# Expert phase: high and low weights in one tensor, second matmul with a 512-wide moving operand into four full PSUM banks, output scaling shared by ScalarE and VectorE

A Trainium2 kernel in raw Bass, reviewed for correctness before it was run.

## The reference

~~~python
import numpy as np
import jax
import jax.numpy as jnp
def _softmax(x, axis=-1):
    return jax.nn.softmax(x, axis=axis)
def _gelu(x):
    return jax.nn.gelu(x, approximate=True)
def _silu(x):
    return jax.nn.silu(x)
def _sigmoid(x):
    return jax.nn.sigmoid(x)
def _layernorm(x, axis=-1, eps=1e-05):
    m = jnp.mean(x, axis=axis, keepdims=True)
    v = jnp.var(x, axis=axis, keepdims=True)
    return (x - m) / jnp.sqrt(v + eps)
def _scatter_add(tgt, idx, src, axis=0):
    return tgt.at[idx].add(src)
def _segment_sum(src, seg, n):
    return jax.ops.segment_sum(src, seg, n)
kernel_name = 'mk_macaron_d1_jaxref_r4_401141'
def setup_inputs(seed: int=0):
    np.random.seed(seed)
    _w = jnp.asarray
    def _L0_attn_setup():
        import jax, jax.numpy as jnp
        import numpy as np
        B, L, D, H = (2, 512, 256, 16)
        d = D // H
        key = jax.random.key(seed)
        ks = jax.random.split(key, 6)
        X = jax.random.normal(ks[0], (B, L, D), dtype=jnp.float32)
        scale = 0.02
        Wq = scale * jax.random.normal(ks[1], (D, D), dtype=jnp.float32)
        Wk = scale * jax.random.normal(ks[2], (D, D), dtype=jnp.float32)
        Wv = scale * jax.random.normal(ks[3], (D, D), dtype=jnp.float32)
        Wc = scale * jax.random.normal(ks[4], (D, D), dtype=jnp.float32)
        Ltri = scale * jax.random.normal(ks[5], (H, d, d), dtype=jnp.float32)
        return {'X': X, 'Wq': Wq, 'Wk': Wk, 'Wv': Wv, 'Wc': Wc, 'Ltri': Ltri}
    _L0_attn_in = _L0_attn_setup()
    def _L0_ffn_setup():
        import math
        import jax, jax.numpy as jnp
        import numpy as np
        TOP_K = 2
        CAP_FACTOR = 1.25
        CLAMP = 10000.0
        key = jax.random.key(seed)
        k1, k2, k3, k4, k5 = jax.random.split(key, 5)
        B, S, D, F, E = (4, 512, 256, 1024, 8)
        std = 0.02
        return {'x': jax.random.normal(k1, (B, S, D), dtype=jnp.float32), 'Wr': jax.random.normal(k2, (D, E), dtype=jnp.float32) * std, 'W1': jax.random.normal(k3, (E, D, F), dtype=jnp.float32) * std, 'W3': jax.random.normal(k4, (E, D, F), dtype=jnp.float32) * std, 'W2': jax.random.normal(k5, (E, F, D), dtype=jnp.float32) * std}
    _L0_ffn_in = _L0_ffn_setup()
    _d = {'L0_attn_X': _L0_attn_in['X'], 'L0_attn_Wq': _L0_attn_in['Wq'], 'L0_attn_Wk': _L0_attn_in['Wk'], 'L0_attn_Wv': _L0_attn_in['Wv'], 'L0_attn_Wc': _L0_attn_in['Wc'], 'L0_attn_Ltri': _L0_attn_in['Ltri'], 'L0_ffn_Wr': _L0_ffn_in['Wr'], 'L0_ffn_W1': _L0_ffn_in['W1'], 'L0_ffn_W3': _L0_ffn_in['W3'], 'L0_ffn_W2': _L0_ffn_in['W2']}
    _x0 = _d['L0_attn_X']
    _d['L0_attn_X'] = jax.random.normal(jax.random.fold_in(jax.random.key(seed), 1), (4, 2048, 256), dtype=_x0.dtype)
    del _x0
    return _d
def reference(L0_attn_X, L0_attn_Wq, L0_attn_Wk, L0_attn_Wv, L0_attn_Wc, L0_attn_Ltri, L0_ffn_Wr, L0_ffn_W1, L0_ffn_W3, L0_ffn_W2):
    def _L0_attn_ref(X, Wq, Wk, Wv, Wc, Ltri):
        import jax, jax.numpy as jnp
        import numpy as np
        B, L, D, H = (2, 512, 256, 16)
        d = D // H
        Bsz, Lq, Dm = X.shape
        Q = (X @ Wq.T).reshape(Bsz, Lq, H, d)
        K = (X @ Wk.T).reshape(Bsz, Lq, H, d)
        V = (X @ Wv.T).reshape(Bsz, Lq, H, d)
        KV = jnp.einsum('blhd,blhe->blhde', K, V)
        KVc = jnp.cumsum(KV, axis=1)
        Y = jnp.einsum('blhd,blhde->blhe', Q, KVc)
        mask = jnp.tril(jnp.ones((1, d, d), dtype=X.dtype))
        Lm = Ltri * mask
        Bm = Lm @ jnp.swapaxes(Lm, -2, -1)
        Y = jnp.einsum('hed,blhd->blhe', Bm, Y)
        Y = Y.reshape(Bsz, Lq, Dm)
        return Y @ Wc.T
    def _L0_ffn_ref(x, Wr, W1, W3, W2):
        import math
        import jax, jax.numpy as jnp
        import numpy as np
        TOP_K = 2
        CAP_FACTOR = 1.25
        CLAMP = 10000.0
        B, S, D = x.shape
        E = Wr.shape[1]
        K = TOP_K
        T = B * S
        cap = max(1, math.ceil(T * K * CAP_FACTOR / E))
        xf = x.reshape(T, D)
        logits = jnp.clip(xf @ Wr, -CLAMP, CLAMP)
        top_v, top_i = jax.lax.top_k(logits, K)
        m = jnp.max(top_v, axis=-1, keepdims=True)
        expv = jnp.exp(top_v - m)
        top_p = expv / (jnp.sum(expv, axis=-1, keepdims=True) + 1e-12)
        Sp = T * K
        experts = top_i.reshape(Sp)
        weights = top_p.reshape(Sp)
        tokens = jnp.repeat(jnp.arange(T), K)
        oh = experts[:, None] == jnp.arange(E)[None, :]
        pos = jnp.sum(jnp.cumsum(oh.astype(jnp.int32), axis=0) * oh, axis=-1) - 1
        kept = pos < cap
        pos_safe = jnp.where(kept, pos, cap)
        xe = jnp.zeros((E, cap + 1, D), x.dtype).at[experts, pos_safe].set(xf[tokens])[:, :cap]
        h = jax.nn.silu(jnp.einsum('ecd,edf->ecf', xe, W1)) * jnp.einsum('ecd,edf->ecf', xe, W3)
        ye = jnp.einsum('ecf,efd->ecd', h, W2)
        yp = ye[experts, jnp.minimum(pos_safe, cap - 1)]
        wk = weights * kept.astype(weights.dtype)
        out = jnp.zeros((T, D), x.dtype).at[tokens].add(wk[:, None] * yp)
        return out.reshape(B, S, D)
    x = L0_attn_X
    x = x + 0.5 * _L0_ffn_ref(_layernorm(x, axis=-1), L0_ffn_Wr, L0_ffn_W1, L0_ffn_W3, L0_ffn_W2)
    x = x + _L0_attn_ref(_layernorm(x, axis=-1), L0_attn_Wq, L0_attn_Wk, L0_attn_Wv, L0_attn_Wc, L0_attn_Ltri)
    x = x + 0.5 * _L0_ffn_ref(_layernorm(x, axis=-1), L0_ffn_Wr, L0_ffn_W1, L0_ffn_W3, L0_ffn_W2)
    return x
_drawn_inputs = setup_inputs
def setup_inputs(seed=0):
    import zlib
    import numpy as np
    out = dict(_drawn_inputs(seed))
    spreads = {}
    factors = {'L0_attn_Wq': 3.036,
     'L0_attn_Wk': 2.973,
     'L0_attn_Wv': 3.026,
     'L0_attn_Wc': 2.998,
     'L0_attn_Ltri': 4.086,
     'L0_ffn_Wr': 12.063,
     'L0_ffn_W1': 3.937,
     'L0_ffn_W3': 3.898,
     'L0_ffn_W2': 3.884}
    for name, (base, spread) in spreads.items():
        noise = np.random.default_rng([zlib.crc32(name.encode()), seed]).standard_normal(out[name].shape)
        drawn = base * np.exp(spread * noise) if base else spread * noise
        out[name] = jnp.asarray(drawn.astype(out[name].dtype))
    for name, factor in factors.items():
        out[name] = (out[name] * factor).astype(out[name].dtype)
    return out
~~~

## The kernel before

This version passed the check below.

Parts that the change does not touch are left out, as marked.

~~~python
from contextlib import ExitStack
import concourse.bass as bass
from concourse import mybir
F32 = mybir.dt.float32
F32R = mybir.dt.float32r
BF16 = mybir.dt.bfloat16
I32 = mybir.dt.int32
U32 = mybir.dt.uint32
ALU = mybir.AluOpType
ACT = mybir.ActivationFunctionType
AX_X = mybir.AxisListType.X
P = 128
T = 4 * 2048
D = 256
KD = D // P
E = 8
TOPK = 2
F = 1024
KF = F // P
CAP = -(-T * TOPK * 5 // (4 * E))
H = 16
HD = D // H
HH = P // HD
BIG, SMALL = 4, 3
UPE = CAP // P
MIN_UNITS, GAP = 13, 15
MAX_BIG, MAX_SMALL, MAX_TILES = 3, 4, 6
TAIL = 2 * BIG
SLOTS = E * CAP
WCOLS = KD * 2 * F + KF * D
W2AT = KD * 2 * F
PIECES = 12
PIECE = WCOLS // PIECES
NR = 8
GR = T // (NR * P)
WEIGHTS = [range(2 * i, 2 * i + 2) for i in range(PIECES // 2)] + [()]
ROWS = T + (BIG + 1) * P
SCOLS = SLOTS // P
EPS = 1e-5
CLAMP = 10000.0
DROPPED = 1.0e6
MIDDLE = T // 2
RSQRT_SEED = float(0x5F3759DF)
WV = D + E
DX = D + E
MG = 8
NCH = T // P
CB = 2048 // P
MGS = NCH // MG
COUNT, TAB = 4, 7
PAIR = 2 * HD
# ... lines 52 to 55 left out
def wait_alone(eng, sem, value, passed):
    eng.wait_ge(sem, value)
    eng.sem_inc(passed, 1)
def mm3(pe, out, a, b, first, last):
    pe.matmul(out, a[0], b[0], start=first, stop=False)
    pe.matmul(out, a[0], b[1], start=False, stop=False)
    return pe.matmul(out, a[1], b[0], start=False, stop=last)
class Memory:
    def __init__(self, nc, ctx, prefix):
        self.nc, self.ctx, self.prefix = nc, ctx, prefix
    def sb(self, name, shape, dt=F32):
        return self.ctx.enter_context(self.nc.sbuf_tensor(self.prefix + name, shape, dt))
    def ps(self, name):
        return self.ctx.enter_context(self.nc.psum_tensor(self.prefix + name, [P, 512], F32))
    def sem(self, name):
        return self.ctx.enter_context(self.nc.semaphore(self.prefix + name))
# ... lines 72 to 84 left out
class Norm:
# ... lines 86 to 103 left out
    def moments(self, dve, done):
        self.deviation(dve)
        dve.scalar_tensor_tensor(self.shift[:], self.mv[:, :, 0], -1.0, self.rstd[:], ALU.mult, ALU.mult).then_inc(done, 1)
    def scaled(self, act, src, dst, done):
        for c in range(self.n):
# ... lines 109 to 121 left out
class Router:
# ... lines 123 to 191 left out
    def keep_xnT(self, act, g):
        for b in range(self.n // 2):
            act.wait_ge(self.turned, self.n // 2 * g + b + 1)
            bank = self.turn_banks[b % len(self.turn_banks)]
            act.activation(self.xnT[:, :, b * 2 * P:(b + 1) * 2 * P],
                           bank[:].rearrange("p (h t) -> p h t", h=KD), ACT.Copy).then_inc(self.xnT_ready, 1)
    def logits(self, pe, g):
        for c in range(self.n):
# ... lines 200 to 206 left out
    def choose(self, dve, g):
# ... lines 208 to 211 left out
        self.choose_top(dve)
    def choose_scaled(self, dve, raw, rstd):
        n = self.n
        dve.tensor_tensor(self.lg[:], raw, rstd.unsqueeze(2).broadcast_to([P, n, E]), ALU.mult)
# ... lines 216 to 240 left out
    def ranks(self, pe, g):
# ... lines 242 to 248 left out
        pe.matmul(out, self.k.ones[:], self.seen[:].unsqueeze(1).broadcast_to([P, n, E]),
                  start=False, stop=True).then_inc(self.rank_made, 1)
    def place(self, dve, g, b, rows):
        self.place_first(dve, g)
# ... lines 253 to 380 left out
class Setup:
# ... lines 382 to 413 left out
    LOADS = 16 * 7
# ... lines 415 to 458 left out
    def spread_tri(self, dve):
# ... lines 460 to 464 left out
        for a in range(KD):
            dve.tensor_tensor(self.lbd[:, a, :].rearrange("p (h e) -> p h e", e=HD),
                              self.low[:].rearrange("p (h e) -> p h e", e=HD),
                              self.lt[:, a, :].unsqueeze(1).broadcast_to([P, HH, HD]),
                              ALU.mult).then_inc(self.tri_ready, 1)
    def column_means(self, pe):
        pe.wait_ge(self.loads, self.LOADS)
# ... lines 472 to 494 left out
    def keep_heads(self, act):
        act.wait_ge(self.bbd_made, 1)
        act.activation(self.bbd[:], self.pb[:, 0:KD * P].rearrange("p (a n) -> p a n", a=KD),
                       ACT.Copy).then_inc(self.bbd_ready, 1)
        act.wait_ge(self.wcr_made, 1)
        act.activation(self.wc_ext[:, :, D:WV], self.pm[:, 0:KD * E].rearrange("p (a n) -> p a n", a=KD),
                       ACT.Copy).then_inc(self.wcr_ready, 1)
    def fold_heads(self, pe):
        pe.wait_ge(self.bbd_ready, 1)
# ... lines 504 to 507 left out
    def keep_fold(self, act):
        act.wait_ge(self.fold_made, 1)
        for a, bank in enumerate((self.pb, self.pm)):
            act.activation(self.k.fold[:, a, :], bank[:, 0:WV], ACT.Copy)
def piece(t, q):
    return t[:, q * PIECE:(q + 1) * PIECE]
def load_expert(sp, w, e, raw, raw_loaded, n):
    w1, w3, w2 = w
    pick = (lambda t: t[e]) if isinstance(e, int) else (lambda t: t[bass.ds(e, 1)].rearrange("o a b -> (o a) b"))
    for q in range(PIECES):
        wait(sp, raw_loaded[q % 2], 16 * (PIECES // 2 * n + q // 2))
        if q * PIECE < W2AT:
            kk, col = divmod(q * PIECE, 2 * F)
            src = pick(w1 if col < F else w3)[kk * P:(kk + 1) * P, col % F:col % F + PIECE]
            dst = piece(raw, q)
        else:
            row = (q * PIECE - W2AT) // D * P
            src = pick(w2)[row:row + PIECE // D * P, :].rearrange("(k p) d -> p k d", p=P)
            dst = piece(raw, q).rearrange("p (k d) -> p k d", d=D)
        sp.dma_start(dst, src).then_inc(raw_loaded[q % 2], 16)
def wait_raw(eng, raw_loaded, n, q=None):
# ... lines 529 to 533 left out
def route_phase(nc, k, attention, x_in, xn_out, x1_out, out, slot_token, w, slot_a, raw, raw_loaded, tiles_out):
    with ExitStack() as ctx:
        m = Memory(nc, ctx, "r1_")
        xin = [m.sb(f"xin{s}", [P, NR, D]) for s in range(2)]
        xn = [m.sb(f"xn{s}", [P, NR, DX]) for s in range(2)]
        zeros = m.sb("zeros", [P, DX])
        turn_banks = [m.ps(f"turn{i}") for i in range(3)]
        r = Router(m, k, NR, m.ps("rank"), m.ps("table"), turn_banks=turn_banks, lg_bank=m.ps("lg"))
        norm = [Norm(m, f"n{s}", NR) for s in range(2)]
        su = Setup(m, k, attention, m.ps("pb"), m.ps("pm"))
        x_loaded = [m.sem(f"x_loaded{s}") for s in range(2)]
        x_copied = [m.sem(f"x_copied{s}") for s in range(2)]
        xn_stored = [m.sem(f"xn_stored{s}") for s in range(2)]
        w_high = m.sem("w_high")
        w_low = m.sem("w_low")
        n_ready = m.sem("n_ready")
# ... lines 550 to 552 left out
        with nc.Block() as block:
            @block.sync
            def _(sp):
# ... lines 556 to 565 left out
                for g in range(GR):
                    if g + 2 < GR:
                        next_load(g)
                    if g == 1:
                        load_expert(sp, w, 0, raw, raw_loaded, 0)
                    sp.wait_ge(r.gated, g + 1)
                    sp.dma_start(xn_g[g], xn[g % 2][:]).then_inc(xn_stored[g % 2], 16)
                sp.wait_ge(w_low, PIECES)
                load_expert(sp, w, 1, raw, raw_loaded, 1)
                for s in range(2):
                    sp.wait_ge(xn_stored[s], 16 * (GR // 2))
                wait_raw(sp, raw_loaded, 1)
            @block.scalar
            def _(act):
# ... lines 580 to 595 left out
                r.keep_xnT(act, 0)
                for g in range(GR):
                    if g + 1 < GR:
                        copy_x(g + 1)
                        ln(g + 1)
                    r.weigh(act, g)
                    if g + 1 < GR:
                        r.keep_xnT(act, g + 1)
                    if g >= 1:
                        mark(g - 1)
                    if g == 1:
                        su.keep_heads(act)
                    if g >= 1:
                        for q in WEIGHTS[g - 1]:
                            wait_raw(act, raw_loaded, 0, q)
                            act.activation(piece(slot_a[0], q), piece(raw, q), ACT.Copy).then_inc(w_high, 1)
                mark(GR - 1)
                su.keep_fold(act)
                act.wait_ge(cleared, 16 * 3)
                for s in range(2):
                    act.wait_ge(x_copied[s], 16 * (GR // 2))
            @block.vector
            def _(dve):
                def ln(g):
                    dve.wait_ge(x_loaded[g % 2], 16 * (g // 2) + 16)
                    for c in range(NR):
                        norm[g % 2].statistics(dve, xin[g % 2][:, c, :], c)
                    norm[g % 2].moments(dve, n_ready)
                su.numbers(dve)
                dve.tensor_copy(slot_token[:, SCOLS:SCOLS + TAIL], k.spare[:, 0:1].broadcast_to([P, TAIL]))
                dve.memset(zeros[:], 0.0).then_inc(blank, 1)
# ... lines 627 to 638 left out
                    r.pick_cols(dve, g, g % 2, 1, 2)
                    if g == 0:
                        su.center(dve)
                r.tiles(dve, tiles_out)
                dve.wait_ge(r.tabled, GR)
                r.read_table(dve, r.table_bank[:, 0:SCOLS], slot_token)
            @block.gpsimd
            def _(pool):
                su.make_masks(pool)
                pool.wait_ge(su.marks, 1)
                for g in range(GR - 1):
                    r.pick_rows_singly(pool, g, g % 2)
                    if g >= 1:
                        for q in WEIGHTS[g - 1]:
                            pool.wait_ge(w_high, q + 1)
                            pool.tensor_tensor(piece(slot_a[1], q), piece(raw, q), piece(slot_a[0], q).bitcast(F32),
                                               ALU.subtract).then_inc(w_low, 1)
            @block.tensor
            def _(pe):
                pe.wait_ge(su.masks, 1)
                pe.wait_ge(su.wr_loaded, 16)
                r.transposes(pe, 0, xn[0])
                r.logits(pe, 0)
                for g in range(GR):
                    if g + 1 < GR:
                        r.transposes(pe, g + 1, xn[(g + 1) % 2])
                    wait(pe, r.rank_read, g)
                    r.ranks(pe, g)
                    if g + 1 < GR:
                        r.logits(pe, g + 1)
                    if g >= 1:
                        r.tabulate(pe, g - 1, g == 1, False, 2)
                    if g == 0:
                        su.column_means(pe)
                    if g == 1:
                        su.heads(pe)
                su.fold_heads(pe)
                r.count(pe, GR)
                r.tabulate(pe, GR - 1, False, True, 2)
def expert_phase(nc, k, name, xn, acc, slot_token, w, slot_a, raw, raw_loaded, table, loaded):
    with ExitStack() as ctx:
        m = Memory(nc, ctx, name)
        slot_b = [m.sb("wb_hi", [P, WCOLS], F32R), m.sb("wb_lo", [P, WCOLS], F32R)]
        slots = [slot_a, slot_b]
        WIDE = BIG * P
        token = m.sb("token", [P, BIG], I32)
        next_token = m.sb("next_token", [P, BIG], I32)
        next_weight = m.sb("next_weight", [P, BIG])
        held_token = m.sb("held_token", [P, BIG], I32)
        held_weight = m.sb("held_weight", [P, BIG])
        y_token = m.sb("y_token", [P, BIG], I32)
        y_weight = m.sb("y_weight", [P, BIG])
        xrow = m.sb("xrow", [P, BIG, DX])
        xT = [m.sb("xT_hi", [P, KD, WIDE], F32R), m.sb("xT_lo", [P, KD, WIDE], F32R)]
        gate = m.sb("gate", [P, 2, WIDE])
        hid = m.sb("hid", [P, 2, WIDE])
        h = [m.sb("h_hi", [P, KF, WIDE], F32R), m.sb("h_lo", [P, KF, WIDE], F32R)]
        yrow = m.sb("yrow", [P, BIG, D])
        ps1 = [m.ps(f"ps1_{b}") for b in range(2)]
        ps3 = [m.ps(f"ps3_{b}") for b in range(2)]
        psx = m.ctx.enter_context(nc.psum_tensor(name + "psx", [P, KD, WIDE], F32))
        psy = m.ctx.enter_context(nc.psum_tensor(name + "psy", [P, BIG, D], F32))
        token_ready = m.sem("token_ready")
        next_held = m.sem("next_held")
        held = m.sem("held")
        y_meta = m.sem("y_meta")
        x_loaded = m.sem("x_loaded")
        x_turned = m.sem("x_turned")
        x_high = m.sem("x_high")
        x_ready = m.sem("x_ready")
        h_made = m.sem("h_made")
        gated = m.sem("gated")
        hid_ready = m.sem("hid_ready")
        h_high = m.sem("h_high")
        h_ready = m.sem("h_ready")
        y_made = m.sem("y_made")
        y_kept = m.sem("y_kept")
        y_added = m.sem("y_added")
        w_high = m.sem("w_high")
        w_low = m.sem("w_low")
        WORDS = 16 * BIG
        def expert(eng, tile, e, s):
            f = eng.value_load(table.first[0:1, bass.ds(e, 1)], min_val=0, max_val=E * MAX_TILES)
            big = eng.value_load(table.big[0:1, bass.ds(e, 1)], min_val=1, max_val=MAX_BIG)
            small = eng.value_load(table.small[0:1, bass.ds(e, 1)], min_val=1, max_val=MAX_SMALL)
            tile(e, s, SMALL, True, e * UPE, f)
            with eng.Fori(0, big) as t:
                tile(e, s, BIG, False, e * UPE + SMALL + t * BIG, eng.snap(f + 1 + t))
            behind = eng.snap(f + 1 + big)
            at = eng.snap(e * UPE + SMALL + big * BIG)
            with eng.Fori(0, small) as t:
                tile(e, s, SMALL, False, at + t * SMALL, eng.snap(behind + t))
        def experts(eng, tile):
            with eng.Fori(0, E // 2) as i:
                for s in range(2):
                    expert(eng, tile, i * 2 + s, s)
        def total(eng):
            return eng.value_load(table.first[0:1, E:E + 1], min_val=3 * E, max_val=E * MAX_TILES)
        with nc.Block() as block:
            @block.sync
            def _(sp):
                if loaded > 2:
                    load_expert(sp, w, 1, raw, raw_loaded, loaded - 1)
                with sp.Fori(0, E - 2) as e:
                    sp.wait_ge(w_low, PIECES * (e + 2))
                    load_expert(sp, w, e + 2, raw, raw_loaded, e + loaded)
                sp.wait_ge(w_low, PIECES * E)
                load_expert(sp, w, 0, raw, raw_loaded, loaded + E - 2)
                wait_raw(sp, raw_loaded, loaded + E - 2)
            @block.gpsimd
            def _(pool):
                def gather(g):
                    wait_alone(pool, next_held, g + 1, k.passed)
                    for sub in range(BIG):
                        pool.indirect_dma_start(
                            xrow[:, sub, :], None, xn,
                            bass.IndirectOffsetOnAxis(ap=token[:, sub:sub + 1], axis=0),
                            bounds_check=ROWS - 1, oob_is_err=True).then_inc(x_loaded, 16)
                def add(subs):
                    for sub in range(subs):
                        pool.indirect_dma_start(
                            acc, bass.IndirectOffsetOnAxis(ap=y_token[:, sub:sub + 1], axis=0),
                            yrow[:, sub, :], None, bounds_check=ROWS - 1, oob_is_err=True,
                            compute_op=ALU.add).then_inc(y_added, 16)
                def meta(g):
                    pool.wait_ge(y_added, WORDS * g + 16)
                    wait_alone(pool, held, g + 1, k.passed)
                    pool.tensor_copy(y_weight[:], held_weight[:])
                    pool.tensor_copy(y_token[:], held_token[:]).then_inc(y_meta, 1)
                    wait_alone(pool, y_meta, g + 1, k.passed)
                    pool.tensor_copy(held_weight[:], next_weight[:])
                    pool.tensor_copy(held_token[:], next_token[:]).then_inc(held, 1)
                def hold(e, subs, at, g):
                    wait_alone(pool, held, g + 2, k.passed)
                    wait_alone(pool, x_loaded, WORDS * g + WORDS, k.passed)
                    pool.tensor_copy(next_weight[:], xrow[:, :, bass.ds(e + D, 1)].rearrange("p s o -> p (s o)"))
                    if subs < BIG:
                        pool.tensor_copy(next_token[:, subs:BIG], k.spare[:, BIG:BIG + 1])
                    pool.tensor_copy(next_token[:, 0:subs], slot_token[:, bass.ds(at, subs)]).then_inc(next_held, 1)
                def tile(e, s, subs, first, at, g):
                    wait_alone(pool, x_turned, KD * g + KD, k.passed)
                    pool.tensor_copy(token[:], slot_token[:, bass.ds(at, BIG)]).then_inc(token_ready, 1)
                    wait_alone(pool, token_ready, g + 1, k.passed)
                    gather(g)
                    meta(g)
                    hold(e, subs, at, g)
                    wait_alone(pool, y_kept, g + 1, k.passed)
                    add(BIG)
                pool.memset(yrow[:], 0.0)
                pool.memset(held_weight[:], 0.0)
                pool.memset(next_weight[:], 0.0)
                pool.tensor_copy(held_token[:], k.spare[:, 0:BIG])
                pool.tensor_copy(next_token[:], k.spare[:, 0:BIG]).then_inc(next_held, 1)
                pool.tensor_copy(y_token[:], k.spare[:, 0:BIG]).then_inc(held, 1)
                pool.nop().then_inc(y_kept, 2)
                wait_alone(pool, held, 1, k.passed)
                add(1)
# ... lines 796 to 799 left out
                meta(n)
                wait_alone(pool, y_kept, n + 1, k.passed)
                add(BIG)
                pool.wait_ge(y_added, WORDS * n + WORDS + 16)
                wait_alone(pool, held, n + 2, k.passed)
                pool.tensor_copy(y_weight[:], held_weight[:])
                pool.tensor_copy(y_token[:], held_token[:]).then_inc(y_meta, 1)
                wait_alone(pool, y_meta, n + 2, k.passed)
                wait_alone(pool, y_kept, n + 2, k.passed)
                add(SMALL)
                wait_alone(pool, y_added, WORDS * n + WORDS + 16 * SMALL + 16, k.passed)
                wait_alone(pool, x_loaded, WORDS * n + WORDS, k.passed)
            @block.tensor
            def _(pe):
                pe.nop().then_inc(x_turned, KD)
                pe.nop().then_inc(y_made, 1)
                def turn(n_loaded):
                    pe.wait_ge(x_loaded, n_loaded)
                    for half in range(KD):
                        for sub in range(BIG):
                            ins = pe.transpose(psx[:, half, sub * P:(sub + 1) * P],
                                               xrow[:, sub, half * P:(half + 1) * P], k.ident[:])
                        ins.then_inc(x_turned, 1)
                def tile(e, s, subs, first, at, g):
                    hi, lo = slots[s]
                    n = subs * P
                    def wt(at):
                        return hi[:, at:at + P], lo[:, at:at + P]
                    def w2t(f):
                        at = W2AT + f * D
                        return hi[:, at:at + D], lo[:, at:at + D]
                    if first:
                        pe.wait_ge(w_low, PIECES * (e + 1))
                    pe.wait_ge(x_ready, g + 1)
                    for f in range(KF):
                        pe.wait_ge(hid_ready, KF * g + f + 1)
                        for ps, base in ((ps1[f % 2], 0), (ps3[f % 2], F)):
                            for kk in range(KD):
                                ins = mm3(pe, ps[:, 0:n], wt(kk * 2 * F + base + f * P),
                                          (xT[0][:, kk, 0:n], xT[1][:, kk, 0:n]), kk == 0, kk == KD - 1)
                        ins.then_inc(h_made, 1)
                    turn(WORDS * g + 2 * WORDS)
                    pe.wait_ge(y_kept, g + 2)
                    for f in range(KF):
                        pe.wait_ge(h_ready, KF * g + f + 1)
                        for sub in range(subs):
                            own = slice(sub * P, (sub + 1) * P)
                            ins = mm3(pe, psy[:, sub, :], (h[0][:, f, own], h[1][:, f, own]), w2t(f),
                                      f == 0 and sub % 2 == 0, f == KF - 1 and (sub % 2 == 1 or sub == subs - 1))
                    ins.then_inc(y_made, 1)
                turn(WORDS)
                for e in range(E):
                    expert(pe, tile, e, e % 2)
            @block.scalar
            def _(act):
                def high_w(e, s, q):
                    wait_raw(act, raw_loaded, e + loaded - 1, q)
                    act.activation(piece(slots[1 - s][0], q), piece(raw, q), ACT.Copy).then_inc(w_high, 1)
                def high_x(n):
                    for half in range(KD):
                        act.wait_ge(x_turned, n + half)
                        act.activation(xT[0][:, half, :], psx[:, half, :], ACT.Copy).then_inc(x_high, 1)
                def tile(e, s, subs, first, at, g):
                    n = subs * P
                    if first:
                        act.wait_ge(y_made, g + 1)
                    for f in range(KF):
                        act.wait_ge(h_made, KF * g + f + 1)
                        act.wait_ge(hid_ready, KF * g + f + 1)
                        act.activation(gate[:, f % 2, 0:n], ps1[f % 2][:, 0:n], ACT.Silu).then_inc(gated, 1)
                        if first:
                            high_w(e, s, f)
                        act.wait_ge(hid_ready, KF * g + f + 3)
                        act.activation(h[0][:, f, 0:n], hid[:, f % 2, 0:n], ACT.Copy).then_inc(h_high, 1)
                    high_x(KD * g + 2 * KD + 1)
                    if first:
                        for q in range(KF, PIECES):
                            high_w(e, s, q)
                    act.wait_ge(y_made, g + 2)
                    act.wait_ge(y_meta, g + 3)
                    for sub in range(subs):
                        ins = act.activation(yrow[:, sub, :], psy[:, sub, :], ACT.Copy, scale=y_weight[:, sub:sub + 1])
                    ins.then_inc(y_kept, 1)
                high_x(KD + 1)
                experts(act, tile)
            @block.vector
            def _(dve):
                dve.nop().then_inc(hid_ready, 2)
                dve.nop().then_inc(w_low, PIECES)
                def low_w(e, s, q):
                    dve.wait_ge(w_high, PIECES * e + q + 1)
                    dve.tensor_tensor(piece(slots[1 - s][1], q), piece(raw, q), piece(slots[1 - s][0], q).bitcast(F32),
                                      ALU.subtract).then_inc(w_low, 1)
                def low_x(n):
                    for half in range(KD):
                        dve.wait_ge(x_high, n + half)
                        ins = dve.tensor_tensor(xT[1][:, half, :], psx[:, half, :], xT[0][:, half, :].bitcast(F32),
                                                ALU.subtract)
                    ins.then_inc(x_ready, 1)
                def tile(e, s, subs, first, at, g):
                    n = subs * P
                    for f in range(KF):
                        dve.wait_ge(gated, KF * g + f + 1)
                        dve.tensor_tensor(hid[:, f % 2, 0:n], ps3[f % 2][:, 0:n], gate[:, f % 2, 0:n],
                                          ALU.mult).then_inc(hid_ready, 1)
                        dve.wait_ge(h_high, KF * g + f + 1)
                        dve.tensor_tensor(h[1][:, f, 0:n], hid[:, f % 2, 0:n], h[0][:, f, 0:n].bitcast(F32),
                                          ALU.subtract).then_inc(h_ready, 1)
                        if first:
                            low_w(e, s, f)
                    low_x(KD * g + KD + 1)
                    if first:
                        for q in range(KF, PIECES):
                            low_w(e, s, q)
                low_x(1)
                experts(dve, tile)
def middle_phase(nc, k, x1_in, xn_out, x2_out, slot_token, tiles_out):
    with ExitStack() as ctx:
        m = Memory(nc, ctx, "mi_")
        x1 = m.sb("x1", [P, 3, MG, D])
        x2 = m.sb("x2", [P, 2, MG, D])
        xn2 = m.sb("xn2", [P, 2, MG, DX])
        xT = [m.sb(f"xT{b}", [P, KD, P]) for b in range(2)]
        qT = [m.sb(f"qT{b}", [P, KD, P]) for b in range(3)]
        kT = [m.sb(f"kT{b}", [P, KD, P]) for b in range(2)]
        qeo = [m.sb(f"qeo{b}", [P, KD, 2, P]) for b in range(2)]
        vpad = [m.sb(f"vpad{b}", [P, H // 2, 2 * PAIR]) for b in range(3)]
        krow = [m.sb(f"krow{b}", [P, D]) for b in range(2)]
        prob = [m.sb(f"prob{b}", [P, 4, 4, P]) for b in range(2)]
        state = [m.sb(f"state{b}", [P, KD, P]) for b in range(2)]
# ... lines 930 to 935 left out
        sc = m.ctx.enter_context(nc.psum_tensor("mi_sc", [P, 4, 512], F32))
        qk, xv, kv, yo = m.ps("qk"), m.ps("xv"), m.ps("kv"), m.ps("yo")
        r = Router(m, k, MG, xv, xv, rank_at=WV)
        tab = m.sb("tab", [P, SCOLS])
# ... lines 940 to 965 left out
        STEPS = range(-2, NCH + TAB + 1)
        def chunk(n):
            return 0 <= n < NCH
        def states(n):
            return (CB - 1) * (n // CB) + n % CB
        with nc.Block() as block:
            @block.sync
# ... lines 973 to 1100 left out
            def _(act):
                def keep_x(n):
                    act.wait_ge(xt_made, n + 1)
                    act.activation(xT[n % 2][:], xv[:, 0:D].rearrange("p (a t) -> p a t", a=KD),
                                   ACT.Copy).then_inc(xT_ready, 1)
                def keep_k(n):
                    act.wait_ge(qk_made, n + 1)
                    act.activation(kT[n % 2][:], qk[:, D:2 * D].rearrange("p (a t) -> p a t", a=KD),
                                   ACT.Copy).then_inc(k_kept, 1)
                def keep_q(n):
                    q = qk[:, 0:D].rearrange("p (a t) -> p a t", a=KD)
                    act.activation(qeo[n % 2][:, :, 0, :], q, ACT.Copy, scale=k.even[:])
                    act.activation(qeo[n % 2][:, :, 1, :], q, ACT.Copy, scale=k.odd[:])
                    act.activation(qT[n % 3][:], q, ACT.Copy).then_inc(q_kept, 1)
                def keep_v(n):
                    g, c = divmod(n, MG)
# ... lines 1117 to 1120 left out
                    act.activation(v, xv[:, 0:D].rearrange("p (i u e) -> p i u e", u=2, e=HD), ACT.Copy,
                                   scale=rsq[:, g % 2, c:c + 1])
                    act.activation(lgx[:, g % 2, c, :], xv[:, D:WV], ACT.Copy).then_inc(v_kept, 1)
                def keep_y(n):
                    act.wait_ge(y_made, n + 1)
                    act.activation(yT[n % 2][:], yo[:, 0:D].rearrange("p (a t) -> p a t", a=KD),
                                   ACT.Copy).then_inc(yT_ready, 1)
                def keep_krow(n):
                    act.wait_ge(kr_made, n + 1)
                    act.activation(krow[n % 2][:], qk[:, 0:D], ACT.Copy).then_inc(kr_kept, 1)
                def norm_x2(g, c):
                    if c == 0:
# ... lines 1133 to 1159 left out
            def _(dve):
                def mask(n):
                    dve.wait_ge(sc_made, n + 1)
                    wait(dve, y_made, n - 1)
                    for i in range(4):
                        dve.tensor_tensor(prob[n % 2][:, i], sc[:, i, :].rearrange("p (h t) -> p h t", h=4),
                                          k.causal[:].unsqueeze(1).broadcast_to([P, 4, P]),
                                          ALU.mult).then_inc(prob_ready, 1)
                def keep_state(n):
                    if n % CB == CB - 1:
# ... lines 1170 to 1172 left out
                    dve.tensor_tensor(state[(n + 1) % 2][:], kv[:, 0:D].rearrange("p (a t) -> p a t", a=KD),
                                      k.same_head[:].unsqueeze(1).broadcast_to([P, KD, P]),
                                      ALU.mult).then_inc(state_ready, 1)
                def add_out(n):
                    g, c = divmod(n, MG)
# ... lines 1178 to 1184 left out
                    dve.scalar_tensor_tensor(x2[:, g % 2, c, :], yo[:, 0:D], rstd, x1[:, g % 3, c, :],
                                             ALU.mult, ALU.add).then_inc(x2_ready, 1)
                def stats_x1(g, c):
                    if c == 0:
                        dve.wait_ge(x_loaded[g % 3], 16 * (g // 3 + 1))
                    norm1[g % 2].statistics(dve, x1[:, g % 3, c, :], c)
                def moments_x1(g):
                    norm1[g % 2].deviation(dve)
                    dve.tensor_tensor(rsq[:, g % 2, :], norm1[g % 2].rstd[:], norm1[g % 2].rstd[:],
                                      ALU.mult).then_inc(n1_ready, 1)
                def stats_x2(n):
                    g, c = divmod(n, MG)
# ... lines 1197 to 1206 left out
                for n in STEPS:
                    g, c = divmod(n, MG)
                    if c == 3 and g >= 1:
                        wait(dve, v_kept, min(n + 3, NCH))
                        r.place_first(dve, g - 1)
                    if chunk(n + 1):
                        mask(n + 1)
                    if n == NCH + COUNT:
                        r.tiles(dve, tiles_out)
                    if c == TAB and g >= 1:
                        keep_table(g - 1)
                    if chunk(n):
                        keep_state(n)
                    if c == 0 and g >= 1:
                        norm2[(g - 1) % 2].moments(dve, n2_ready)
                    if c == 1 and g >= 1:
                        r.choose_scaled(dve, lgs[:, (g - 1) % 2], norm2[(g - 1) % 2].rstd[:])
                    if c == 3 and g >= 1:
                        wait(dve, xn2_stored[(g - 1) % 2], 16 * ((g - 1) // 2))
                        r.place_rest(dve, (g - 1) % 2, xn2[:, (g - 1) % 2])
                    if c == 3 and g == MGS:
                        r.pick_rows(dve, MGS - 1, (MGS - 1) % 2)
                    if c in (5, 6) and g >= 1:
                        r.pick_cols(dve, g - 1, (g - 1) % 2, c - 5, 2)
                    if chunk(n):
                        add_out(n)
                        stats_x2(n)
                    if c < 4 and 0 <= g < MGS - 1:
                        stats_x1(g + 1, 2 * c)
                        stats_x1(g + 1, 2 * c + 1)
                    if c == 4 and 0 <= g < MGS - 1:
                        moments_x1(g + 1)
                dve.drain()
# ... lines 1240 to 1259 left out
        self.sparef = m.sb("sparef", [P, BIG + 1])
        self.expert = m.sb("expert", [P, E])
        self.region = m.sb("region", [P, E])
        self.passed = m.sem("passed")
        self.wr = m.sb("wr", [P, KD, E])
        self.wqk = m.sb("wqk", [P, KD, 2 * D])
        self.wvr = m.sb("wvr", [P, KD, WV])
        self.fold = m.sb("fold", [P, KD, WV])
def macaron(nc, x, wqT, wkT, wvT, wcT, wc, ltriT, wr, w1, w3, w2, out):
    xn = nc.dram_tensor("normed_rows", (ROWS, DX), F32).ap()
    x1 = nc.dram_tensor("x1", (ROWS, D), F32).ap()
    weights = (w1, w3, w2)
    with ExitStack() as ctx:
        m = Memory(nc, ctx, "c_")
        k = Constants(m)
        slot_a = [m.sb("wa_hi", [P, WCOLS], F32R), m.sb("wa_lo", [P, WCOLS], F32R)]
        raw_loaded = [m.sem(f"raw_loaded{b}") for b in range(2)]
        tiles = [TileTable(m, i) for i in range(2)]
        slot_token = m.sb("slot_token", [P, SCOLS + TAIL], I32)
        attention = dict(wqT=wqT, wkT=wkT, wvT=wvT, wcT=wcT, wc=wc, ltriT=ltriT, wr=wr)
        with ExitStack() as early:
            raw = early.enter_context(nc.sbuf_tensor("raw1", [P, WCOLS], F32))
            route_phase(nc, k, attention, x, xn, x1, out, slot_token, weights, slot_a, raw, raw_loaded, tiles[0])
            expert_phase(nc, k, "e1_", xn, x1, slot_token, weights, slot_a, raw, raw_loaded, tiles[0], 2)
        middle_phase(nc, k, x1, xn, out, slot_token, tiles[1])
        with ExitStack() as late:
            raw = late.enter_context(nc.sbuf_tensor("raw2", [P, WCOLS], F32))
            expert_phase(nc, k, "e2_", xn, out, slot_token, weights, slot_a, raw, raw_loaded, tiles[1], 2 + E)
def kernel(L0_attn_X, L0_attn_Wq, L0_attn_Wk, L0_attn_Wv, L0_attn_Wc, L0_attn_Ltri,
           L0_ffn_Wr, L0_ffn_W1, L0_ffn_W3, L0_ffn_W2):
    import numpy as np
# ... lines 1291 to 1301 left out
    arrays = {n: np.ascontiguousarray(a) for n, a in arrays.items()}
    nc = bacc.Bacc("TRN2", target_bir_lowering=False, num_devices=1)
    args = [nc.dram_tensor(n, a.shape, mybir.dt.from_np(a.dtype), kind="ExternalInput").ap()
            for n, a in arrays.items()]
    out = nc.dram_tensor("out", (ROWS, D), F32, kind="ExternalOutput").ap()
    macaron(nc, *args, out)
    result = run_bass_kernel_spmd(nc, [arrays], core_ids=[0])
    return result.results[0]["out"][0:T].reshape(shape)
~~~

## The change

The second expert matmul streams the high and low halves of W2 together as one 512-column moving operand, so each contraction step needs two matmuls instead of three. Every 128-token block gets a whole PSUM bank: columns 0 to 255 hold the high-by-high product and columns 256 to 511 hold both correction products. Two of the four banks are borrowed from the odd halves of the first matmul's double buffers once their contents have been consumed. ScalarE scales the first half of each bank into `yrow`, and VectorE adds the scaled second half, block by block, behind a new semaphore `y_scaled`.

~~~diff
--- before.py
+++ after.py
@@ -607,9 +607,9 @@
                         su.keep_heads(act)
                     if g >= 1:
                         for q in WEIGHTS[g - 1]:
                             wait_raw(act, raw_loaded, 0, q)
-                            act.activation(piece(slot_a[0], q), piece(raw, q), ACT.Copy).then_inc(w_high, 1)
+                            act.activation(piece(slot_a[:, 0], q), piece(raw, q), ACT.Copy).then_inc(w_high, 1)
                 mark(GR - 1)
                 su.keep_fold(act)
                 act.wait_ge(cleared, 16 * 3)
                 for s in range(2):
@@ -650,9 +650,9 @@
                     r.pick_rows_singly(pool, g, g % 2)
                     if g >= 1:
                         for q in WEIGHTS[g - 1]:
                             pool.wait_ge(w_high, q + 1)
-                            pool.tensor_tensor(piece(slot_a[1], q), piece(raw, q), piece(slot_a[0], q).bitcast(F32),
+                            pool.tensor_tensor(piece(slot_a[:, 1], q), piece(raw, q), piece(slot_a[:, 0], q).bitcast(F32),
                                                ALU.subtract).then_inc(w_low, 1)
             @block.tensor
             def _(pe):
                 pe.wait_ge(su.masks, 1)
@@ -677,9 +677,9 @@
                 r.tabulate(pe, GR - 1, False, True, 2)
 def expert_phase(nc, k, name, xn, acc, slot_token, w, slot_a, raw, raw_loaded, table, loaded):
     with ExitStack() as ctx:
         m = Memory(nc, ctx, name)
-        slot_b = [m.sb("wb_hi", [P, WCOLS], F32R), m.sb("wb_lo", [P, WCOLS], F32R)]
+        slot_b = m.sb("wb", [P, 2, WCOLS], F32R)
         slots = [slot_a, slot_b]
         WIDE = BIG * P
         token = m.sb("token", [P, BIG], I32)
         next_token = m.sb("next_token", [P, BIG], I32)
@@ -695,10 +695,10 @@
         h = [m.sb("h_hi", [P, KF, WIDE], F32R), m.sb("h_lo", [P, KF, WIDE], F32R)]
         yrow = m.sb("yrow", [P, BIG, D])
         ps1 = [m.ps(f"ps1_{b}") for b in range(2)]
         ps3 = [m.ps(f"ps3_{b}") for b in range(2)]
+        ybank = [m.ps("psy_0"), m.ps("psy_1"), ps1[1], ps3[1]]
         psx = m.ctx.enter_context(nc.psum_tensor(name + "psx", [P, KD, WIDE], F32))
-        psy = m.ctx.enter_context(nc.psum_tensor(name + "psy", [P, BIG, D], F32))
         token_ready = m.sem("token_ready")
         next_held = m.sem("next_held")
         held = m.sem("held")
         y_meta = m.sem("y_meta")
@@ -711,8 +711,9 @@
         hid_ready = m.sem("hid_ready")
         h_high = m.sem("h_high")
         h_ready = m.sem("h_ready")
         y_made = m.sem("y_made")
+        y_scaled = m.sem("y_scaled")
         y_kept = m.sem("y_kept")
         y_added = m.sem("y_added")
         w_high = m.sem("w_high")
         w_low = m.sem("w_low")
@@ -820,42 +821,52 @@
                             ins = pe.transpose(psx[:, half, sub * P:(sub + 1) * P],
                                                xrow[:, sub, half * P:(half + 1) * P], k.ident[:])
                         ins.then_inc(x_turned, 1)
                 def tile(e, s, subs, first, at, g):
-                    hi, lo = slots[s]
+                    both = slots[s]
                     n = subs * P
                     def wt(at):
-                        return hi[:, at:at + P], lo[:, at:at + P]
-                    def w2t(f):
+                        return both[:, 0, at:at + P], both[:, 1, at:at + P]
+                    def second(f, of):
                         at = W2AT + f * D
-                        return hi[:, at:at + D], lo[:, at:at + D]
+                        for sub in of:
+                            own, bank = slice(sub * P, (sub + 1) * P), ybank[sub]
+                            pe.matmul(bank[:].rearrange("p (u d) -> p u d", u=2), h[0][:, f, own],
+                                      both[:, :, at:at + D], start=(f == 0), stop=False)
+                            ins = pe.matmul(bank[:, D:2 * D], h[1][:, f, own], both[:, 0, at:at + D],
+                                            start=False, stop=(f == KF - 1))
+                        return ins
                     if first:
                         pe.wait_ge(w_low, PIECES * (e + 1))
                     pe.wait_ge(x_ready, g + 1)
                     for f in range(KF):
                         pe.wait_ge(hid_ready, KF * g + f + 1)
+                        if f == 1:
+                            pe.wait_ge(y_kept, g + 2)
                         for ps, base in ((ps1[f % 2], 0), (ps3[f % 2], F)):
                             for kk in range(KD):
                                 ins = mm3(pe, ps[:, 0:n], wt(kk * 2 * F + base + f * P),
                                           (xT[0][:, kk, 0:n], xT[1][:, kk, 0:n]), kk == 0, kk == KD - 1)
                         ins.then_inc(h_made, 1)
                     turn(WORDS * g + 2 * WORDS)
-                    pe.wait_ge(y_kept, g + 2)
-                    for f in range(KF):
+                    for f in range(2):
                         pe.wait_ge(h_ready, KF * g + f + 1)
-                        for sub in range(subs):
-                            own = slice(sub * P, (sub + 1) * P)
-                            ins = mm3(pe, psy[:, sub, :], (h[0][:, f, own], h[1][:, f, own]), w2t(f),
-                                      f == 0 and sub % 2 == 0, f == KF - 1 and (sub % 2 == 1 or sub == subs - 1))
+                        second(f, range(2))
+                    pe.wait_ge(hid_ready, KF * g + KF + 2)
+                    for f in range(2):
+                        second(f, range(2, subs))
+                    for f in range(2, KF):
+                        pe.wait_ge(h_ready, KF * g + f + 1)
+                        ins = second(f, range(subs))
                     ins.then_inc(y_made, 1)
                 turn(WORDS)
                 for e in range(E):
                     expert(pe, tile, e, e % 2)
             @block.scalar
             def _(act):
                 def high_w(e, s, q):
                     wait_raw(act, raw_loaded, e + loaded - 1, q)
-                    act.activation(piece(slots[1 - s][0], q), piece(raw, q), ACT.Copy).then_inc(w_high, 1)
+                    act.activation(piece(slots[1 - s][:, 0], q), piece(raw, q), ACT.Copy).then_inc(w_high, 1)
                 def high_x(n):
                     for half in range(KD):
                         act.wait_ge(x_turned, n + half)
                         act.activation(xT[0][:, half, :], psx[:, half, :], ACT.Copy).then_inc(x_high, 1)
@@ -876,20 +887,22 @@
                         for q in range(KF, PIECES):
                             high_w(e, s, q)
                     act.wait_ge(y_made, g + 2)
                     act.wait_ge(y_meta, g + 3)
-                    for sub in range(subs):
-                        ins = act.activation(yrow[:, sub, :], psy[:, sub, :], ACT.Copy, scale=y_weight[:, sub:sub + 1])
-                    ins.then_inc(y_kept, 1)
+                    for sub in reversed(range(subs)):
+                        act.activation(yrow[:, sub, :], ybank[sub][:, 0:D], ACT.Copy,
+                                       scale=y_weight[:, sub:sub + 1]).then_inc(y_scaled, 1)
+                        if subs < BIG and sub == 0:
+                            act.sem_inc(y_scaled, BIG - SMALL)
                 high_x(KD + 1)
                 experts(act, tile)
             @block.vector
             def _(dve):
                 dve.nop().then_inc(hid_ready, 2)
                 dve.nop().then_inc(w_low, PIECES)
                 def low_w(e, s, q):
                     dve.wait_ge(w_high, PIECES * e + q + 1)
-                    dve.tensor_tensor(piece(slots[1 - s][1], q), piece(raw, q), piece(slots[1 - s][0], q).bitcast(F32),
+                    dve.tensor_tensor(piece(slots[1 - s][:, 1], q), piece(raw, q), piece(slots[1 - s][:, 0], q).bitcast(F32),
                                       ALU.subtract).then_inc(w_low, 1)
                 def low_x(n):
                     for half in range(KD):
                         dve.wait_ge(x_high, n + half)
@@ -910,8 +923,13 @@
                     low_x(KD * g + KD + 1)
                     if first:
                         for q in range(KF, PIECES):
                             low_w(e, s, q)
+                    for i, sub in enumerate(reversed(range(subs))):
+                        dve.wait_ge(y_scaled, BIG * g + i + 1)
+                        ins = dve.scalar_tensor_tensor(yrow[:, sub, :], ybank[sub][:, D:2 * D], y_weight[:, sub:sub + 1],
+                                                       yrow[:, sub, :], ALU.mult, ALU.add)
+                    ins.then_inc(y_kept, 1)
                 low_x(1)
                 experts(dve, tile)
 def middle_phase(nc, k, x1_in, xn_out, x2_out, slot_token, tiles_out):
     with ExitStack() as ctx:
@@ -1271,9 +1289,9 @@
     weights = (w1, w3, w2)
     with ExitStack() as ctx:
         m = Memory(nc, ctx, "c_")
         k = Constants(m)
-        slot_a = [m.sb("wa_hi", [P, WCOLS], F32R), m.sb("wa_lo", [P, WCOLS], F32R)]
+        slot_a = m.sb("wa", [P, 2, WCOLS], F32R)
         raw_loaded = [m.sem(f"raw_loaded{b}") for b in range(2)]
         tiles = [TileTable(m, i) for i in range(2)]
         slot_token = m.sb("slot_token", [P, SCOLS + TAIL], I32)
         attention = dict(wqT=wqT, wkT=wkT, wvT=wvT, wcT=wcT, wc=wc, ltriT=ltriT, wr=wr)
~~~

## The check

The check is the build for the chip, then a run in the instruction-level simulator with its race detector on. The run must end, and the outputs must be finite and agree with the reference within bounds. The ways it can end:

A. it passes
B. a data race: two accesses to the same memory (SBUF, PSUM or DRAM) that nothing orders, a PSUM bank conflict among them
C. a semaphore race: a wait that different increments can meet, or an increment or clear that is not ordered with a wait and can change what the wait sees
D. deadlock or hang: instructions wait on each other for ever, whether the build finds the cycle, the simulator stops, or the run times out
E. NaN or inf turns up in an output or on the way
F. wrong values: finite, but they differ from the reference by more than the check allows
G. a read of memory that was never written or still holds another tile's data, or an access out of bounds
H. the build refuses the kernel: no space, an operand or instruction that the hardware rules do not allow, or a check of the builder such as low-precision accumulation
I. the chip stops the program with an error

## The review, before the run

**PSUM space and groups.** Before: ps1 ×2, ps3 ×2, psx 2, psy 2, which is 8 banks. Now psy_0 and psy_1 replace psy, still 8. `start=(f == 0)` sits on the full-bank matmul, so both halves begin clean. The h_lo·w_hi matmul then adds into `bank[:, D:2 * D]`. The stop flag lands on only half the bank, but the old code also stopped a shared bank through its last sub only. Safe.

**Borrowed banks ps1[1], ps3[1].**
- Taking them: `pe.wait_ge(hid_ready, KF * g + KF + 2)` equals the initial 2 plus all 8(g+1) hids. VectorE has then read ps3[1] for f=7, and ScalarE has read ps1[1] through `gated`.
- Giving them back: at f=1 the wait `y_kept, g + 2` equals the initial 2 plus g kept tiles, so tile g-1 is finished. It also covers psy_0 and psy_1.

**Deadlock from the earlier y_kept wait.** Tile g-1 kept needs `y_meta` g+2, hence meta(g+1). That needs turns 0..g, and turn g is in PE tile g-1. Pool tile g's add needs only tile g-2 kept. No cycle, and the tail with meta(n) and `y_kept` n+2 also closes.

**yrow and y_weight reuse.** ScalarE writes yrow for tile g after y_meta g+3, which follows the adds of tile g-1. meta(g+3) overwrites y_weight only after the add that waited for y_kept g+3, which VectorE's last read raises. Safe.

**Layout and operands.** `both[:, :, at:at+D]` is [P,2,256] and matches the rearranged bank; N is 512. SBUF bytes are unchanged. `scalar_tensor_tensor` has one PSUM tensor input, and the operand order matches `add_out`. Half 0 plus half 1 gives the same three products as before. Finite and correct.

**y_scaled, the least trusted place.** VectorE waits `BIG * g + i + 1`, so each tile must add 4. BIG tiles do so with four activation completions. SMALL tiles add three completions plus this:

`if subs < BIG and sub == 0: act.sem_inc(y_scaled, BIG - SMALL)`

The total is right, but the order is not established. The three `.then_inc(y_scaled, 1)` fire when their activations complete. `sem_inc` is a separate instruction that touches no data and runs on the sequencer. The Trainium skill's PSUM page says that a semaphore increment on a trailing sequencer instruction follows only the dispatch of earlier engine work, not its completion, and that the increment belongs on the producing instruction or on a drain.

Take tile 0, which is SMALL. VectorE waits for 1, 2 and 3 for subs 2, 1 and 0. ScalarE can queue all three activations, and the extra +1 may land at any moment after that.
- Wait 3 can be met by sub 2, sub 1 and the `sem_inc`, while sub 0 is still being scaled.
- Wait 1 can be met by the `sem_inc` alone.

VectorE would then read `yrow[:, sub, :]` before ScalarE's write lands, with both engines in the same `ybank[sub]`. `y_kept` could also rise early and release the bank to PE. No later line orders the padding increment after the activations, and VectorE never waits for the fourth count. Every expert begins with a SMALL tile, so this is met at once.

The earlier kernel's padding increments, such as `dve.nop().then_inc(hid_ready, 2)`, come before any engine increment from the same engine, so they are not precedent. A pass needs the checker to treat `sem_inc` as ordered behind ScalarE's completions. If it keeps the two apart, the ambiguous wait comes up before the data access it guards.

Chances: A 33, B 13, C 43, D 3, E 1, F 2, G 1, H 3, I 1.

Forecast: C

## The result

The version failed with a semaphore race.

~~~text
SemaphoreRace: DVE (I-9143) waits for semaphore $159 e1_y_scaled >= 1, which can be met by Activation (I-8432) (incremented it to 1) and also by Activation (I-8435) (incremented it to 4): on hardware the wait may pass after either.
~~~

## The repair

A later version passed the same check. Against the failing version:

~~~diff
--- before.py
+++ after.py
@@ -884,21 +884,19 @@
                         act.activation(h[0][:, f, 0:n], hid[:, f % 2, 0:n], ACT.Copy).then_inc(h_high, 1)
                     high_x(KD * g + 2 * KD + 1)
                     if first:
                         for q in range(KF, PIECES):
                             high_w(e, s, q)
                     act.wait_ge(y_made, g + 2)
                     act.wait_ge(y_meta, g + 3)
                     for sub in reversed(range(subs)):
                         act.activation(yrow[:, sub, :], ybank[sub][:, 0:D], ACT.Copy,
-                                       scale=y_weight[:, sub:sub + 1]).then_inc(y_scaled, 1)
-                        if subs < BIG and sub == 0:
-                            act.sem_inc(y_scaled, BIG - SMALL)
+                                       scale=y_weight[:, sub:sub + 1]).then_inc(y_scaled, 1 if sub else 1 + BIG - subs)
                 high_x(KD + 1)
                 experts(act, tile)
             @block.vector
             def _(dve):
                 dve.nop().then_inc(hid_ready, 2)
                 dve.nop().then_inc(w_low, PIECES)
                 def low_w(e, s, q):
                     dve.wait_ge(w_high, PIECES * e + q + 1)
                     dve.tensor_tensor(piece(slots[1 - s][:, 1], q), piece(raw, q), piece(slots[1 - s][:, 0], q).bitcast(F32),
~~~

## Why

**The fault.** In the rewritten scaling loop ScalarE raises `y_scaled` from two kinds of instruction. Each activation carries `.then_inc(y_scaled, 1)`. After the last activation of a three-block tile, a separate instruction tops the count up to four:

`if subs < BIG and sub == 0:`
`act.sem_inc(y_scaled, BIG - SMALL)`

VectorE consumes the counts with `dve.wait_ge(y_scaled, BIG * g + i + 1)`. Each wait is meant to say that one particular block of `yrow` has been written.

**The arithmetic of the message.** A wait for 1 needs `BIG * g + i + 1 = 1`, so g = 0 and i = 0. Every expert begins with `tile(e, s, SMALL, True, e * UPE, f)`, so tile 0 has `subs = 3`. ScalarE goes through sub 2, 1, 0:

- the sub 2 activation raises the count to 1;
- the sub 1 activation raises it to 2;
- the sub 0 activation raises it to 3;
- `sem_inc` adds `BIG - SMALL` = 1 and raises it to 4.

These counts fit the two instructions that the tool names: Activation I-8432 "incremented it to 1" is the sub 2 activation, and Activation I-8435 "incremented it to 4" is the `sem_inc`. The simulated run took the harmless order. The detector objects because nothing enforces that order.

**Why the order is open.** An activation's increment fires when that activation completes. The `sem_inc` is a semaphore instruction of its own. As the Trainium skill's page "PSUM — Partial Sum Buffer" explains, such instructions run on the sequencer, which waits only for earlier engine work to be dispatched, not completed. ScalarE stands at no wait between the first activation of the loop and the `sem_inc`. The extra 1 may therefore arrive while all three activations are still in flight.

The wait for 1 can then pass with no block scaled. By the same count the wait for 2 can pass after one block, and the wait for 3 after two. VectorE would then read `yrow[:, sub, :]` before ScalarE has written it.

The total of four per tile is right, and tile 1's first wait, for 5, lines up. A check of totals alone does not find this fault.

**The repair.** The `sem_inc` is gone and the padding rides on the activation of sub 0:

`.then_inc(y_scaled, 1 if sub else 1 + BIG - subs)`

With `subs = 3` the steps are 1, 1 and 1 + 4 − 3 = 2, so the count goes 1, 2, 4. With `subs = 4` the last step is 1 and the count goes 1, 2, 3, 4. Every increment is now made by the completion of an activation that writes `yrow`. VectorE's third wait in a three-block tile passes on the jump from 2 to 4, which happens when sub 0 is done.

This is a cure and not a silencing: the only increment of `y_scaled` not tied to finished data has been removed, and VectorE's waits keep their meaning. Nothing else changes in the repair. The passing run also shows that the shared weight tensors, the borrowed PSUM banks and the 512-wide matmuls pass the check as written.

**Not settled.** The message names only the wait for 1. That the waits for 2 and 3 in tile 0, and those of later three-block tiles, have the same defect follows from the code but was not reported separately. How often the early order would occur on hardware is not run.

## On a chip

Yes, it could do harm: VectorE could add into a `yrow` block that ScalarE then overwrites, losing the correction term, and both engines could read one bank of `ybank` at once. The Trainium skill's page "PSUM — Partial Sum Buffer" supports the early increment, and it says that two engines on one bank and quadrant raise a collision error even when both only read. How often the timing would allow it is not run.

## The review in hindsight

The forecast was right, in letter and in cause. The deciding step was to go past the total ("The total is right, but the order is not established") and ask which instruction makes each increment. The review then worked out tile 0 and wrote "Wait 1 can be met by the `sem_inc` alone", which is the pairing that the tool reported.

It also said why the semaphore check would speak before any data check: the ambiguous wait comes before the access it guards. The doubt it kept, whether the checker separates `sem_inc` from ScalarE's completions, could not be closed from the code, and the run closed it.

Its clearances of the borrowed banks, of the earlier `y_kept` wait and of the reuse of `yrow` and `y_weight` agree with the later pass. Neither run contradicts a step of the review.

## What to carry to other kernels

When a tile of a smaller size must bring a semaphore to the same total as a full one, and one engine's instructions raise it in order, put the extra count on that engine's last producing instruction, not on a separate semaphore instruction behind it. Correct totals are not enough: for every wait value, list each increment that could be the one to reach it, and ask whether it proves that the data is written. Look hardest where one semaphore is raised both by engine completions and by sequencer instructions of the same engine.
